# A change to a kernel

A Trainium2 kernel in raw Bass. Each change is traced through the code before it is run; then its result is given, and at the end why.

## The inputs

The reference program's inputs, by name, type and shape:

~~~text
x: float32 [625, 512]
src: int32 [10000]
dst: int32 [10000]
L0_gnn_W1: float32 [512, 512]
L0_gnn_b1: float32 [512]
L0_gnn_W2: float32 [512, 512]
L0_gnn_b2: float32 [512]
L0_ffn_gate_w: float32 [8, 512]
L0_ffn_gate_b: float32 [8]
L0_ffn_w1: float32 [8, 512, 2048]
L0_ffn_b1: float32 [8, 2048]
L0_ffn_w2: float32 [8, 2048, 512]
L0_ffn_b2: float32 [8, 512]
L1_gnn_W1: float32 [512, 512]
L1_gnn_b1: float32 [512]
L1_gnn_W2: float32 [512, 512]
L1_gnn_b2: float32 [512]
L1_ffn_gamma_norm: float32 [512]
L1_ffn_Wq_w: float32 [512, 16384]
L1_ffn_Wq_b: float32 [16384]
L1_ffn_Wkv_w: float32 [512, 2048]
L1_ffn_Wkv_b: float32 [2048]
L1_ffn_aw1_w: float32 [1024, 100]
L1_ffn_aw1_b: float32 [100]
L1_ffn_aw2_w: float32 [100, 100]
L1_ffn_aw2_b: float32 [100]
L1_ffn_wz_g1: float32 [16384]
L1_ffn_wz_w1: float32 [16384, 1024]
L1_ffn_wz_b1: float32 [1024]
L1_ffn_wz_g2: float32 [1024]
L1_ffn_wz_w2: float32 [1024, 512]
L1_ffn_wz_b2: float32 [512]
~~~

## The kernel

This version passes the check below. Parts that the changes do not touch are left out, as marked.

~~~python
import concourse.bass as bass
from concourse import mybir
from contextlib import ExitStack
import math
class Count:
    def __init__(self, sem):
        self.sem, self.n, self.at, self.seen = sem, 0, {}, set()
    def up(self, *key):
        assert key not in self.seen, key
        self.seen.add(key)
        self.n += 1
        self.at[key] = self.n
        return self.sem, 1
    def of(self, *key):
        return self.sem, self.at.get(key, 1) if Count.planning else self.at[key]
    planning = True
class Nothing:
    def then_inc(self, sem, n):
        return self
f32, f32r, f16, i32 = mybir.dt.float32, mybir.dt.float32r, mybir.dt.float16, mybir.dt.int32
ALU, ACT, AX = mybir.AluOpType, mybir.ActivationFunctionType, mybir.AxisListType
class Engine:
    def __init__(self, q):
        self.q, self.passed = q, {}
    def wait_ge(self, sem, n):
        if self.passed.get(id(sem), 0) < n:
            self.passed[id(sem)] = n
            if self.q is not None:
                self.q.wait_ge(sem, n)
    def mm(self, o, l, r, start, stop, skip=False):
        if self.q is None:
            return Nothing()
        if skip:
            return self.q.matmul(o, l, r, start=start, stop=stop, skip_group_check=True)
        return self.q.matmul(o, l, r, start=start, stop=stop)
    def tr(self, o, i, idn):
        return Nothing() if self.q is None else self.q.transpose(o, i, idn)
    def tt(self, o, a, b, op):
        return Nothing() if self.q is None else self.q.tensor_tensor(out=o, in0=a, in1=b, op=op)
# ... lines 40 to 53 left out
    def act(self, o, i, f, bias=None, scale=None, acc=None):
        if self.q is None:
            return Nothing()
        kw = {}
        if bias is not None:
            kw["bias"] = bias
        if scale is not None:
            kw["scale"] = scale
        if acc is not None:
            kw["accum_out"] = acc
        return self.q.activation(o, i, f, **kw)
    def cp(self, o, i):
        return Nothing() if self.q is None else self.q.tensor_copy(o, i)
    def rcp(self, o, i):
        return Nothing() if self.q is None else self.q.reciprocal(o, i)
    def fill(self, o, x):
        return Nothing() if self.q is None else self.q.memset(o, x)
    def reduce(self, o, i, op, negate=False):
        if self.q is None:
# ... lines 73 to 76 left out
    def stats(self, o, i):
        return Nothing() if self.q is None else self.q.bn_stats(o, i)
    def aggr(self, o, i):
        return Nothing() if self.q is None else self.q.bn_aggr(o, i)
    def iota(self, o, pattern):
        if self.q is None:
            return Nothing()
        return self.q.iota(o, pattern=pattern, base=0, channel_multiplier=0, allow_small_or_imprecise_dtypes=True)
    def select(self, o, op, fill, pattern, mult):
        if self.q is None:
            return Nothing()
        return self.q.affine_select(out=o, in_=o, compare_op=op, fill=fill, base=0, pattern=pattern, channel_multiplier=mult)
    def dma(self, dst, src):
        return Nothing() if self.q is None else self.q.dma_start(dst, src)
def program(nc, I, out):
# ... lines 92 to 95 left out
    NG, NH, L = 8, 128, 100
# ... lines 97 to 99 left out
    with ctx:
# ... lines 101 to 103 left out
        def count(name):
            counts.append(Count(sem(name)))
            return counts[-1]
        place = {}
        def at(name, shape, dt, off):
            size = 4 if dt in (f32, f32r, i32) else 2
            n = size
            for k in shape[1:]:
                n *= k
            place[name] = off + (n + 31) // 32 * 32
            assert BASE + off + n <= nc.sbuf_usable_end, (name, off, n)
            return nc.alloc_sbuf_tensor_at(name, shape, dt, offset=BASE + off)
        def after(name):
            return place[name]
        PS = ctx.enter_context(nc.psum_tensor("PS", [128, 8, 512], f32))
# ... lines 119 to 121 left out
        SM = at("SM", [128, 512], f32, after("ones"))
        bqT = at("bqT", [128, 128], f32, after("SM"))
        g1T = at("g1T", [128, 128], f32, after("bqT"))
# ... lines 125 to 159 left out
            srcs.append(I["L1_ffn_Wkv_w"][:, 512 * c:512 * c + 512].rearrange("(k p) n -> p k n", p=128))
# ... lines 161 to 167 stand in the diff
            else:
# ... lines 169 to 173 left out
        def slot_of(n):
            return n % 8 if n < NFIRST else (n - NFIRST + 2) % 4
# ... lines 176 to 182 left out
        def load(q, n):
            k, src = slot_of(n), srcs[n]
            dst = RAW[k][:, :, :] if src.shape[1] == 4 else RAW[k][:, :, :].rearrange("p a b -> p (a b)").rearrange("p (a b) -> p a b", a=src.shape[1])
            return q.dma(dst, src).then_inc(s_raw[k], 16)
# ... lines 187 to 244 left out
        R = [{k: sm(5) for k in names} | {k: sm(10) for k in ("ss", "nn", "rr")} for _ in range(2)]
# ... lines 246 to 249 left out
        def v_layernorm(q, U, c, stat, pw, done, n, x_ready):
# ... lines 251 to 259 left out
            for t in range(T5):
                q.ts(U[:, t, :], X[:, t, :], c["mv"][:, 2 * t:2 * t + 1], c["rs"][:, t:t + 1], ALU.subtract, ALU.mult).then_inc(*done.up(n, t))
# ... lines 262 to 406 left out
        def v_scaled(q, k):
# ... lines 408 to 412 left out
            for t in range(T5):
                q.wait_ge(*th_done.of(k, t))
                q.stt(TL[:, t, :], M[:, t, :], S[k][:, t:t + 1], TH[:, t, :].bitcast(f32), ALU.mult, ALU.subtract).then_inc(*tl_done.up(k, t))
# ... lines 416 to 424 left out
        def sp_gnn0(q):
# ... lines 426 to 433 left out
            q.dma(bqT[:, :], I["L1_ffn_Wq_b"]).then_inc(s_vec, 16)
# ... lines 435 to 445 left out
        def g_gnn0(q):
            q.iota(io16[:, :], [[1, 626]]).then_inc(*const.up("iota"))
            q.fill(injl[:, :], INJ[0])
            q.fill(injr[:, :], INJ[1]).then_inc(*const.up("rows"))
            q.wait_ge(*const.of("rows"))
# ... lines 451 to 476 left out
        def a_gnn0(q):
# ... lines 478 to 513 left out
            rows = a_rows(q, 0)
# ... lines 515 to 563 left out
        def v_gnn0(q):
            q.wait_ge(s_edge, 32)
            q.cp(src_f[:, :], edgi[:, 0, :]).then_inc(*edge_f.up("src"))
            q.cp(dst_m[:, :], edgi[:, 1, :]).then_inc(*edge_f.up("raw"))
            q.wait_ge(*edge_f.of("raw"))
# ... lines 569 to 599 left out
            def w_low(n, h):
                q.wait_ge(*wh_done.of(n, h))
                q.tt(WL0[n][:, 2 * h:2 * h + 2, :], RAW[slot_of(n)][:, 2 * h:2 * h + 2, :], WH0[n][:, 2 * h:2 * h + 2, :].bitcast(f32), ALU.subtract).then_inc(*wl_done.up(n, h))
# ... lines 603 to 657 left out
            rows = v_rows(q, 0)
# ... lines 659 to 683 left out
            rows = v_rows(q, 1)
# ... lines 685 to 836 left out
        HW = [at(f"HW{k}", [128, 2048], f32r, SCR + 8192 * k) for k in range(4)]
        LW = [at(f"LW{k}", [128, 2048], f32r, RAWO + 8192 * k) for k in range(8)]
# ... lines 839 to 931 left out
        def a_moe(q):
            def weights(i):
# ... lines 934 to 936 left out
                raw = moe_raw(m)
# ... lines 938 to 953 left out
            def rows(t):
# ... lines 955 to 986 left out
            def up(e, c):
                b = c % 2
                q.wait_ge(*w_used.of(8 * e + c))
                if 4 * e + c >= 2:
                    q.wait_ge(*hs_t.of(*divmod(4 * e + c - 2, 4)))
                q.act(HS[:, b, :], PS[0:CS, b, :], ACT.Copy).then_inc(*hs_done.up(e, c))
# ... lines 993 to 1042 left out
        def v_moe(q):
            def weights(i):
# ... lines 1045 to 1047 left out
                raw, lo, hi = moe_raw(m), LW[slot_of(N_MOE + m)], HW[i % 4]
# ... lines 1049 to 1123 left out
            def rest(t):
                q.wait_ge(*xfh_done.of(t))
                q.tt(XFL[:, t, :], MU[:, t, :], XFH[:, t, :].bitcast(f32), ALU.subtract).then_inc(*xfl_done.up(t))
# ... lines 1127 to 1156 left out
            def dispatch(e):
# ... lines 1158 to 1161 left out
                q.cp(sw[k][:, 0:2], PS[0:CS, 7, 0:2]).then_inc(*sw_v.up(e, "two"))
                q.wait_ge(*sw_v.of(e, "two"))
                q.tt(sw[k][:, 2:3], sw[k][:, 0:1], sw[k][:, 1:2], ALU.add).then_inc(*sw_v.up(e, "sum"))
            def gathered_T(e):
                q.wait_ge(*xg_hi.of(e))
                q.tt(XGL[:, e % 2, :], PS[:, 5, 0:4 * CS], XGH[:, e % 2, :].bitcast(f32), ALU.subtract).then_inc(*xg_lo.up(e))
            def gelu(e, c):
# ... lines 1169 to 1175 left out
                q.tt(lo, gt, hi.bitcast(f32), ALU.subtract).then_inc(*gelu_v.up(e, c, "lo"))
            def scale(e):
# ... lines 1178 to 1186 left out
                q.stt(OSL[:, k, :], OT[:, :], sw[k][:, 2:3], OS[:, k, :].bitcast(f32), ALU.mult, ALU.subtract).then_inc(*os_lo.up(e))
# ... lines 1188 to 1307 left out
            def up(e, c):
                m, b, n = 8 * e + c, c % 2, 0
                q.wait_ge(*w_lo.of(m, 1))
                q.wait_ge(*xg_lo.of(e))
                q.wait_ge(*free[b])
                for kk in range(4):
                    for (x, w) in moe_parts(m, kk):
                        i = q.mm(PS[0:CS, b, :], (XGH, XGL)[x][:, e % 2, CS * kk:CS * kk + CS], w, n == 0, n == 11)
                        n += 1
                i.then_inc(*w_used.up(m))
                free[b] = hs_done.of(e, c)
# ... lines 1319 to 1429 left out
        def v_counts(q):
            q.wait_ge(*w_used.of(chunk(6 * NE - 1)))
            for m in range(T5):
                q.wait_ge(*gch_done.of(m))
                q.tt(GCL[:, m, :], CT[:, m, :], GCH[:, m, :].bitcast(f32), ALU.subtract).then_inc(*gcl_done.up(m))
        def a_gnn1(q):
            def keys():
                q.wait_ge(*key_mm.of("a2"))
                q.act(A2H[:, :, :], PS[:, 0, 0:4 * L].rearrange("p (a b) -> p a b", a=4), ACT.Copy).then_inc(*key_a.up("a2"))
                q.wait_ge(*key_mm.of("ac"))
                q.wait_ge(s_bk, 32)
                q.act(acol[:, 0:1], PS[0:L, 1, 0:1], ACT.Identity, bias=acol[:, 0:1]).then_inc(*key_a.up("ac"))
# ... lines 1442 to 1460 left out
        def v_gnn1(q):
# ... lines 1462 to 1473 left out
            for t in range(T5):
                q.ts(GU[:, t, :], X[:, t, :], c["mv"][:, 2 * t:2 * t + 1], c["rs"][:, t:t + 1], ALU.subtract, ALU.mult).then_inc(*gm_v.up("T", t))
            for t in range(T5):
                q.wait_ge(*th_done.of("g", 0, t))
                q.tt(GTL[:, t, :], GU[:, t, :], GTH[:, t, :].bitcast(f32), ALU.subtract).then_inc(*tl_done.up("g", 0, t))
            q.wait_ge(*key_a.of("a2"))
            q.tt(A2L[:, :, :], PS[:, 0, 0:4 * L].rearrange("p (a b) -> p a b", a=4), A2H[:, :, :].bitcast(f32), ALU.subtract).then_inc(*key_v.up())
            for k in range(2):
                W = RAW[slot_of(N_GNN1 + k)]
                for h in range(2):
                    r = slice(2 * h, 2 * h + 2)
                    q.wait_ge(*gwh_done.of(k, h))
                    q.tt(GWL[k][:, r, :], W[:, r, :], GWH[k][:, r, :].bitcast(f32), ALU.subtract).then_inc(*gwl_done.up(k, h))
            q.wait_ge(s_gbias, 48)
            for f in range(4):
                q.wait_ge(*u2_hi.of("g", 0, f))
                q.tt(halves(GUL[:, f, :]), pair(f), halves(GUH[:, f, :]).bitcast(f32), ALU.subtract).then_inc(*u2_lo.up("g", 0, f))
            def low(t):
                q.wait_ge(*th_done.of("g", 1, t))
                q.tt(GTL[:, t, :], GU[:, t, :], GTH[:, t, :].bitcast(f32), ALU.subtract).then_inc(*tl_done.up("g", 1, t))
# ... lines 1494 to 1503 left out
            for f in range(4):
                q.wait_ge(*u2_hi.of("g", 1, f))
                q.tt(halves(GUL[:, f, :]), pair(f), halves(GUH[:, f, :]).bitcast(f32), ALU.subtract).then_inc(*u2_lo.up("g", 1, f))
# ... lines 1507 to 1560 left out
        cols[0] = 0
# ... lines 1562 to 1568 stand in the diff
        ZQ = at("ZQ", [128, NP], f32, after("ZS"))
        EE = [at(f"EE{k}", [P, T5, 4, L], f32, after("ZQ") + 8000 * (1 - k)) for k in range(2)]
        WQO = after("EE0")
        WQ = [[at(f"WQ{k}{p}", [128, 512], f32r, WQO + 2048 * (2 * k + p)) for p in range(2)] for k in range(2)]
        MH = at("MH", [128, 4, 4, L], f32r, after("WQ11"))
        ML = at("ML", [128, 4, 4, L], f32r, after("MH"))
        MF = [at(f"MF{k}", [128, 4, L], f32, after("ML") + 1600 * k) for k in range(2)]
# ... lines 1576 to 1582 left out
        XL = at("XL", [128, 4, NP], f32r, after("XH"))
# ... lines 1584 to 1594 stand in the diff
        XP = at("XP", [128, 4, L], f32, after("E1"))
# ... lines 1596 to 1599 left out
        CR = at("CR", [16, 4, L], f32, after("CB1"))
        U1 = at("U1", [L + 1, 626], f32, place["MH"] - 6400)
        WX = at("WX", [L, 625], f32, after("U1"))
        assert ZO <= PW and after("fU") <= after("ZL") and after("WX") <= place["gUH"] - 10048 and after("CR") <= RAWO
        OB = at("OB", [P, D], f32, CTO)
        OT1 = at("OT1", [P, 2, D], f32, after("OB"))
        assert after("OT1") <= after("KCL")
        RZ = at("RZ", [128, NP], f32, after("KCL"))
# ... lines 1608 to 1612 left out
        SQT = at("SQT", [128, 2, NP], f32, VO)
# ... lines 1614 to 1625 left out
        pool_mm, pool_a, pool_v = count("pool_mm"), count("pool_a"), count("pool_v")
        kv_mm, kc_hi, kc_lo = count("kv_mm"), count("kc_hi"), count("kc_lo")
        vc_hi, vc_lo = count("vc_hi"), count("vc_lo")
# ... lines 1629 to 1634 stand in the diff
        acc_mm, acc_v = count("acc_mm"), count("acc_v")
# ... lines 1636 to 1639 left out
        hv = ((0, 374), (374, 625))
# ... lines 1641 to 1663 stand in the diff
            r, part = (i - 8) // 2, (i - 8) % 2
            return [(r, 4 * part + m, half) for m in range(4) for half in range(2)] if 0 <= r < NH // 2 else []
        crow = nc.dram_tensor("c_rows", (NH, L), f32, kind="Internal").ap()
        def rows_of(q, j):
            if j >= 2:
                q.wait_ge(*lg_v.of(j - 2, "add", 4))
            q.dma(CB[j % 2][:, :], crow[4 * j:4 * j + 4, :].rearrange("(a h) l -> a (h l)", a=1).broadcast_to([P, 4 * L])).then_inc(s_cb[j % 2], 16)
        def sp_ffn1(q):
# ... lines 1672 to 1696 stand in the diff
            q.wait_ge(*lg_mm.of(NH // 4 - 1, 4))
# ... lines 1698 to 1704 left out
        def g_ffn1(q):
# ... lines 1706 to 1708 left out
            def piece(kind, b, k):
                src, hi, lo = piece_parts(kind, b, k)
                q.wait_ge(*ws_hi.of(kind, b, k))
                q.tt(lo, src, hi.bitcast(f32), ALU.subtract).then_inc(*ws_lo.up(kind, b, k))
            def z_(h):
                q.wait_ge(*z_hi.of(h, "sq"))
                q.wait_ge(*(z_sum.of(h - 1) if h else z_sum.of("zero")))
                q.tt(ZS[:, :], ZS[:, :], ZQ[:, :], ALU.add).then_inc(*z_sum.up(h))
            def hidden(m):
                q.wait_ge(*h1_a.of(m, "silu"))
                q.wait_ge(*z_mm.of(NH - 1))
                if m >= 2:
                    q.wait_ge(*h1_sum.of(m - 2))
                q.tt(SQT[:, m % 2, :], ACC[:, m, :], ACC[:, m, :], ALU.mult).then_inc(*h1_sq.up(m))
# ... lines 1723 to 1744 stand in the diff
                if i == LAST:
# ... lines 1746 to 1748 left out
                if i == LAST - 2:
# ... lines 1750 to 1752 left out
                    q.wait_ge(*lg_v.of(NH // 4 - 1, "add", 4))
# ... lines 1754 to 1757 left out
                if 0 <= r < NH // 2:
                    piece(1, r, 2 * part)
                    piece(1, r, 2 * part + 1)
                if i == LAST - 1:
# ... lines 1762 to 1767 left out
        def a_ffn1(q):
            def piece(kind, b, k):
# ... lines 1770 to 1777 stand in the diff
                    q.wait_ge(*lg_mm.of(NH // 4 - 1, 4))
                    q.wait_ge(*at_t.of(NH - 5))
                q.act(hi, src, ACT.Copy).then_inc(*ws_hi.up(kind, b, k))
# ... lines 1781 to 1785 left out
            def turned(t):
                q.wait_ge(*fx_t.of(t))
                q.act(XH[:, :, P * t:P * t + P], four(PS[:, FT_BANK[t], 0:500]), ACT.Copy).then_inc(*fx_hi.up(t))
            def silu(h):
                lo, hi = hv[h]
                q.wait_ge(*pool_mm.of("u1", h))
                q.wait_ge(*f_v.of("one"))
# ... lines 1793 to 1799 stand in the diff
            silu(0)
# ... lines 1801 to 1803 left out
            for h, (lo, hi) in enumerate(hv):
                q.wait_ge(*pool_v.of("wx", "max"))
                q.act(WX[:, lo:hi], PS[0:L, 4 + h, 0:hi - lo], ACT.Exp, bias=wsm[:, 2:3], acc=wsm[:, 3 + h:4 + h]).then_inc(*pool_a.up("wx", h))
            for t in range(T5):
                q.wait_ge(*pool_v.of("w", "max"))
                q.act(E1[:, t, :], PS[0:P, 6, L * t:L * t + L], ACT.Exp, bias=fm5[:, t:t + 1], acc=fs5[:, t:t + 1]).then_inc(*pool_a.up("w", t))
            q.wait_ge(*pool_mm.of("xp"))
# ... lines 1811 to 1819 stand in the diff
            def bias_rows(b):
# ... lines 1821 to 1829 stand in the diff
                q.wait_ge(*z_mm.of(h))
                if h // 2 >= 2:
                    q.wait_ge(*acc_mm.of(h // 2 - 2, 7, 1))
                q.act(halves(ZH[:, s, :]), p2, ACT.Copy, scale=g1T[:, h:h + 1]).then_inc(*z_hi.up(h, "hi"))
# ... lines 1834 to 1843 stand in the diff
                q.wait_ge(*m_v.of(h))
                if h >= 4:
                    q.wait_ge(*lg_mm.of(h // 4 - 1, 4))
                q.act(MH[:, :, h % 4, :], MF[h % 2][:, :, :], ACT.Copy).then_inc(*m_hi.up(h))
            def softmax_exp(h):
                j, c, k = h // 4, h % 4, h % 2
                q.wait_ge(*lg_v.of(j, "neg"))
                if h >= 2:
                    q.wait_ge(*sm_v.of(h - 2, "rcp"))
                for t in range(T5):
                    n = q.act(EE[j % 2][:, t, c, :], EE[j % 2][:, t, c, :], ACT.Exp, bias=mcol[j % 2][:, t, c:c + 1], scale=SC, acc=scol[k][:, t:t + 1])
                n.then_inc(*exp_a.up(h))
            def attT(h):
                q.wait_ge(*at_t.of(h))
                if h:
                    q.wait_ge(*z_mm.of(h - 1))
                q.wait_ge(*pool_v.of("at", "pad"))
                for n, (b, lo, hi) in enumerate(at_parts):
                    q.act(ATH[:, lo:hi], PS[0:L, b, 0:hi - lo], ACT.Copy).then_inc(*at_hi.up(h, n))
            def hidden(m):
                q.wait_ge(*h1_v.of(m))
                q.act(ACC[:, m, :], ACC[:, m, :], ACT.Silu, bias=miT[:, 4 + m:5 + m]).then_inc(*h1_a.up(m, "silu"))
                q.wait_ge(*h1_a.of(m, "silu"))
# ... lines 1867 to 1899 stand in the diff
                    piece(1, r, 2 * part + 1)
                if i == LAST - 1:
                    q.wait_ge(*rz_mm.of("rows"))
                    q.wait_ge(*lg_v.of(NH // 4 - 1, "add", 4))
# ... lines 1904 to 1912 left out
        def v_ffn1(q):
# ... lines 1914 to 1917 left out
            def rest(t):
                q.wait_ge(*fx_hi.of(t))
                q.tt(XL[:, :, P * t:P * t + P], four(PS[:, FT_BANK[t], 0:500]), XH[:, :, P * t:P * t + P].bitcast(f32), ALU.subtract).then_inc(*fx_lo.up(t))
            for t in range(T5):
# ... lines 1922 to 1931 left out
                q.stt(FU[:, t, :], X[:, t, :], mean, GM[:, :], ALU.subtract, ALU.mult).then_inc(*f_v.up("T", t))
# ... lines 1933 to 1936 left out
            for h, (lo, hi) in enumerate(hv):
                q.wait_ge(*pool_mm.of("wx", h))
                q.reduce(wsm[:, h:h + 1], PS[0:L, 4 + h, 0:hi - lo], ALU.max, negate=True).then_inc(*pool_v.up("wx", "max", h))
            q.wait_ge(*pool_v.of("wx", "max", 1))
            q.tt(wsm[:, 2:3], wsm[:, 0:1], wsm[:, 1:2], ALU.min).then_inc(*pool_v.up("wx", "max"))
            q.wait_ge(*pool_mm.of("w"))
            q.reduce(fm5, PS[0:P, 6, 0:500].rearrange("p (t l) -> p t l", t=T5), ALU.max, negate=True).then_inc(*pool_v.up("w", "max"))
            q.wait_ge(*pool_a.of("wx", 1))
            q.tt(wsm[:, 5:6], wsm[:, 3:4], wsm[:, 4:5], ALU.add).then_inc(*pool_v.up("wx", "sum"))
            q.wait_ge(*pool_v.of("wx", "sum"))
            q.rcp(wsm[:, 5:6], wsm[:, 5:6]).then_inc(*pool_v.up("wx", "rcp"))
            q.wait_ge(*pool_v.of("wx", "rcp"))
            q.ts(DGW[:, :], ident[0:L, 0:L], wsm[:, 5:6], 1.0 / (2 * L), ALU.mult, ALU.mult).then_inc(*pool_v.up("wx", "diag"))
            q.wait_ge(*pool_a.of("w", 4))
            q.rcp(fs5, fs5).then_inc(*pool_v.up("w", "rcp"))
            q.wait_ge(*pool_v.of("w", "rcp"))
            q.ts(fs5, fs5, 1.0 / (2 * 625), None, ALU.mult).then_inc(*pool_v.up("w", "scale"))
            q.wait_ge(*pool_v.of("w", "scale"))
            q.wait_ge(*pool_mm.of("wxt"))
            for t in range(T5):
                q.stt(W_[:, t, :], E1[:, t, :], fs5[:, t:t + 1], PS[0:P, 7, L * t:L * t + L], ALU.mult, ALU.add).then_inc(*pool_v.up("w", t))
            q.wait_ge(*pool_mm.of("xp"))
            q.cp(XP[:, 2:4, :], PS[:, 1, 0:2 * L].rearrange("p (f l) -> p f l", f=2)).then_inc(*pool_v.up("xp"))
            q.wait_ge(*pool_mm.of("cs"))
# ... lines 1961 to 1973 stand in the diff
                s = 2 * ((h // 2) % 2) + h % 2
                q.wait_ge(*z_hi.of(h, "sq"))
# ... lines 1976 to 1982 stand in the diff
                    q.wait_ge(*at_t.of(4 * j - 5))
# ... lines 1984 to 1991 left out
            def softmax_end(h):
                E, k = EE[(h // 4) % 2][:, :, h % 4, :], h % 2
                q.wait_ge(*exp_a.of(h))
                q.rcp(rcol[k], scol[k]).then_inc(*sm_v.up(h, "rcp"))
                q.wait_ge(*sm_v.of(h, "rcp"))
                q.tt(E, E, bl(rcol[k]), ALU.mult).then_inc(*sm_v.up(h, "e"))
            def att_lo(h):
                for n, (b, lo, hi) in enumerate(at_parts):
                    q.wait_ge(*at_hi.of(h, n))
                    q.tt(ATL[:, lo:hi], PS[0:L, b, 0:hi - lo], ATH[:, lo:hi].bitcast(f32), ALU.subtract).then_inc(*at_lo.up(h, n))
# ... lines 2002 to 2009 left out
            def hidden(m):
                q.wait_ge(*rz_a.of())
                q.wait_ge(*rz_v.of("pad"))
                q.wait_ge(*acc_v.of(NH // 2 - 1, m, 1))
                q.tt(ACC[:, m, :], ACC[:, m, :], RZ[:, :], ALU.mult).then_inc(*h1_v.up(m))
            def hidden_lo(m):
                q.wait_ge(*h1_a.of(m, "hi"))
                q.stt(H1L[:, m, :], ACC[:, m, :], miT[:, 12 + m:13 + m], H1H[:, m, :].bitcast(f32), ALU.mult, ALU.subtract).then_inc(*h1_lo.up(m))
            def squares(m):
                q.wait_ge(*h1_sq.of(m))
                if m == 0:
                    q.cp(SQS[:, :], SQT[:, 0, :]).then_inc(*h1_sum.up(m))
# ... lines 2022 to 2031 stand in the diff
                    for m in range(4):
# ... lines 2033 to 2036 left out
                        hidden(m + 2)
# ... lines 2038 to 2049 stand in the diff
                    q.wait_ge(*rz_mm.of("ss"))
                    q.cp(rz, PS[0:P, 1, 0:5]).then_inc(*rz_v.up("cp"))
# ... lines 2052 to 2055 left out
                    q.wait_ge(*rz_v.of("rcp"))
                    q.ts(rz, rz, float(NH * 128) ** 0.5, None, ALU.mult).then_inc(*rz_v.up("rz"))
# ... lines 2058 to 2069 stand in the diff
                    for m in range(2):
                        hidden(m)
# ... lines 2072 to 2097 left out
        def pe_ffn1(q):
# ... lines 2099 to 2119 left out
            def second(h):
                lo, hi = hv[h]
                q.wait_ge(*pool_a.of("u1", h))
                q.wait_ge(s_aw, 32)
                q.wait_ge(*(fx_lo.of(0) if h else gm_v.of(1, "x", 4)))
                q.mm(PS[0:L, 4 + h, 0:hi - lo], aw2[0:L, :], U1[0:L, lo:hi], True, True).then_inc(*pool_mm.up("wx", h))
# ... lines 2126 to 2143 left out
            q.wait_ge(*pool_a.of("wx", 1))
            q.wait_ge(*pool_v.of("wx", "diag"))
# ... lines 2146 to 2150 left out
            for t in range(T5):
                q.wait_ge(*pool_v.of("w", t))
                for f in range(4):
                    i = q.mm(PS[:, f // 2, L * (f % 2):L * (f % 2) + L], FU[:, t, 128 * f:128 * f + 128], W_[:, t, :], t == 0 and f % 2 == 0, t == 4, skip=True)
            i.then_inc(*pool_mm.up("xp"))
            q.wait_ge(*pool_a.of("wx", 0))
            for t in range(T5):
                i = q.mm(PS[0:1, 4, 0:L], ones[0:P, 0:1], W_[:, t, :], t == 0, t == 4)
            i.then_inc(*pool_mm.up("cs"))
            q.wait_ge(*pool_a.of("xp"))
            q.wait_ge(*pool_v.of("xp"))
            def keys(g):
                q.wait_ge(*landed(N_KV + g // 4))
                b, o = 2 + g // 4, L * (g % 4)
                for k in range(4):
                    q.mm(PS[:, b, o:o + L], kvw[g // 4][:, k, 128 * (g % 4):128 * (g % 4) + 128], XP[:, k, :], k == 0, False)
                q.wait_ge(*pool_v.of("cs"))
                q.wait_ge(s_kb, 16)
# ... lines 2169 to 2188 stand in the diff
                    q.wait_ge(*at_lo.of(h, 1))
                    q.wait_ge(*vc_lo.of(2 + h // 64))
                    q.wait_ge(*free[2 + half])
                    for n, (l, r) in enumerate(((VCH, ATH), (VCH, ATL), (VCL, ATH))):
                        i = q.mm(PS[:, 2 + half, 0:HALF], l[:, 128 * g:128 * g + 128], r[:, HALF * half:HALF * half + HALF], n == 0, n == 2)
# ... lines 2194 to 2212 stand in the diff
                    for (x, m) in ((XH, MH), (XL, MH), (XH, ML)):
# ... lines 2214 to 2218 left out
            def attT(h):
                q.wait_ge(*sm_v.of(h, "e"))
                q.wait_ge(*free[2])
                q.wait_ge(*free[3])
                for t in range(T5):
                    o = PS[0:L, 2, P * t:P * t + P] if t < 4 else PS[0:L, 3, 0:P]
                    i = q.tr(o, EE[(h // 4) % 2][:, t, h % 4, :], ident[0:P, 0:P])
                i.then_inc(*at_t.up(h))
                free[2], free[3] = at_lo.of(h, 0), at_lo.of(h, 1)
            def wz(r, m, half):
# ... lines 2229 to 2232 left out
                for par in range(2):
                    zs = 2 * (r % 2) + par
                    for (w, z) in ((0, ZH), (0, ZL), (1, ZH)):
# ... lines 2236 to 2240 left out
            def last(m, t):
# ... lines 2242 to 2245 left out
                for n, (l, w) in enumerate(((H1H, 0), (H1H, 1), (H1L, 0))):
# ... lines 2247 to 2276 stand in the diff
                    for t in range(T5):
# ... lines 2278 to 2282 left out
                if i == LAST - 1:
# ... lines 2284 to 2289 left out
                    j.then_inc(*rz_mm.up("rows"))
# ... lines 2291 to 2336 left out
        def _(q):
            sync_program(Engine(q))
        @block.gpsimd
        def _(q):
            gpsimd_program(Engine(q))
        @block.scalar
        def _(q):
            scalar_program(Engine(q))
        @block.vector
        def _(q):
            vector_program(Engine(q))
        @block.tensor
        def _(q):
# ... lines 2350 to 2357 left out
def kernel(**inputs):
# ... lines 2359 to 2364 left out
    for name in _INS:
# ... lines 2366 to 2370 left out
        aps[name] = nc.dram_tensor(f"in_{name}", a.shape, _mybir.dt.from_np(a.dtype), kind="ExternalInput").ap()
    turned = dict(L1_ffn_Wk_T=_np.asarray(inputs["L1_ffn_Wkv_w"])[:, :1024].T,
                  L1_ffn_bk_T=_np.asarray(inputs["L1_ffn_Wkv_b"])[:1024].reshape(8, 128).T)
    for name, a in turned.items():
        arrays[f"in_{name}"] = _np.ascontiguousarray(a)
        aps[name] = nc.dram_tensor(f"in_{name}", a.shape, _mybir.dt.from_np(a.dtype), kind="ExternalInput").ap()
    out = nc.dram_tensor("out_0", (625, 512), _mybir.dt.float32, kind="ExternalOutput").ap()
# ... lines 2378 to 2380 left out
~~~

## The check

Each version is built for the chip and then run in the instruction-level simulator with its race detector on. The run must end, and the outputs must be finite and agree with the reference within bounds. A version can fail by a data race, a semaphore race, a deadlock, NaN or inf, wrong values, a read of memory that it has not written, or a refusal by the build. The simulator fills memory that was never written with NaN and refuses most reads of bytes that still belong to an earlier tile.

## Change 1, to the kernel above

~~~diff
--- before.py
+++ after.py
@@ -161,7 +161,7 @@
         N_MOE, N_TK, N_GNN1, N_KV, NFIRST = 2, 66, 68, 70, 74
         assert len(srcs) == NFIRST
         order = {}
-        for _, kind, b in sorted([(4 * b - 1, 0, b) for b in range(32)] + [(2 * r + 6, 1, r) for r in range(64)]):
+        for _, kind, b in sorted([(4 * b - 2, 0, b) for b in range(32)] + [(2 * r + 6, 1, r) for r in range(64)]):
             order[(kind, b)] = len(srcs)
             if kind == 0:
                 srcs.append(I["L1_ffn_Wq_w"][512 * b:512 * b + 512, :].rearrange("(k p) n -> p k n", p=128))
@@ -1562,7 +1562,6 @@
         KC = at("KCL", [128, NG, 2 * L], f32r, CTO)
         KCH, KCL = KC[:, :, 0:L], KC[:, :, L:2 * L]
         CB = [at(f"CB{k}", [P, 4 * L], f32, after("KCL") + 1600 * k) for k in range(2)]
-        KCF = at("KCF", [128, NG, L], f32, after("KCL"))
         assert after("CB1") <= RAWO
         ACC = at("ACC", [128, 8, NP], f32, RAWO + 4 * 8192)
         ZS = at("ZS", [128, NP], f32, after("ACC"))
@@ -1584,11 +1583,13 @@
         VO = after("XL")
         VCH = at("VCH", [L, 1024], f32r, VO)
         VCL = at("VCL", [L, 1024], f32r, after("VCH"))
+        WQ += [[at(f"WQ{k}{p}", [128, 512], f32r, VO + 2048 * (2 * (k - 2) + p)) for p in range(2)] for k in (2, 3)]
         ATH = at("ATH", [L, NP], f32r, after("VCL"))
         ATL = at("ATL", [L, NP], f32r, after("ATH"))
         ZO = after("ATL")
         ZH = at("ZH", [128, 4, NP], f32r, ZO)
         ZL = at("ZL", [128, 4, NP], f32r, after("ZH"))
+        KCF = [at("KCF0", [128, 4, L], f32, after("KCL")), at("KCF1", [128, 4, L], f32, after("ZL") - 1600)]
         KBR = at("KBR", [1, 2048], f32, WSO)
         W_ = at("Wp", [P, T5, L], f32, after("KBR"))
         E1 = at("E1", [P, T5, L], f32, after("Wp"))
@@ -1629,6 +1630,7 @@
         ws_hi, ws_lo = count("ws_hi"), count("ws_lo")
         s_cb = [sem(f"s_cb{k}") for k in range(2)]
         m_mm, m_v, m_hi, m_lo = count("m_mm"), count("m_v"), count("m_hi"), count("m_lo")
+        m_first = count("m_first")
         lg_mm, lg_v, exp_a, sm_v = count("lg_mm"), count("lg_v"), count("exp_a"), count("sm_v")
         at_t, at_hi, at_lo = count("at_t"), count("at_hi"), count("at_lo")
         z_mm, z_hi, z_lo, z_sum = count("z_mm"), count("z_hi"), count("z_lo"), count("z_sum")
@@ -1641,23 +1643,36 @@
         at_parts = ((2, 0, 500), (3, 500, 625))
         FT_BANK = (5, 6, 7, 0, 1)
         VMIN = 1e-29 / D
+        def low_of(h):
+            return m_first.of(h) if h < 4 else m_lo.of(h)
         def four(ap):
             return ap.rearrange("p (f n) -> p f n", f=4)
         def bl(ap):
             return ap.unsqueeze(2).broadcast_to([P, T5, L])
-        def m_psum():
-            return PS[:, 0:2, 0:8 * L // 2].rearrange("p b (k w l) -> p b k w l", k=2, w=2)
+        def m_psum(h):
+            return PS[:, m_bank(h):m_bank(h) + 2, 0:8 * L // 2].rearrange("p b (k w l) -> p b k w l", k=2, w=2)
         def m_sbuf(h):
             return MF[h % 2][:, :, :].rearrange("p (b k) l -> p b k l", b=2)
+        def wq(h):
+            return WQ[h if h < 4 else h % 2]
         def piece_parts(kind, b, k):
             raw = RAW[slot_of(order[(kind, b)])][:, k, :]
             if kind == 0:
-                return raw, WQ[k % 2][0][:, :], WQ[k % 2][1][:, :]
+                return raw, wq(4 * b + k)[0][:, :], wq(4 * b + k)[1][:, :]
             w = WS[2 + b % 2] if kind == 1 else W2[b]
             return raw, w[0][:, 512 * k:512 * k + 512], w[1][:, 512 * k:512 * k + 512]
-        LAST = NH + 7
+        FIRST, LAST = 3, NH + 7
+        def head_of(i, lag):
+            h = i - lag + 1
+            if not 0 <= h < 4:
+                h = i - lag
+                if not 4 <= h < NH:
+                    return None
+            return h
         def burst_of(i):
-            return i // 4 - 1 if i % 4 == 0 and 4 <= i <= NH else None
+            return i // 4 if i % 4 == 3 and i < NH else None
+        def m_bank(h):
+            return 4 if h in (1, 3) else 0
         def wz_bank(m, half):
             return (6, 7, 4, 5)[(2 * m + half) % 4]
         def wz_todo(i):
@@ -1672,25 +1687,25 @@
             for t in range(T5):
                 q.wait_ge(*gm_v.of(1, "x", t))
             q.dma(KBR[:, :], row("L1_ffn_Wkv_b")).then_inc(s_kb, 16)
-            q.wait_ge(*kv_mm.of("V", 2))
-            load(q, NFIRST + 2)
             q.wait_ge(*kc_hi.of("rows", 0))
             q.dma(crow[0:64, :].rearrange("(g h) l -> h g l", g=4), CR[:, :, :]).then_inc(s_cr, 16)
             q.wait_ge(s_cr, 16)
             rows_of(q, 0)
+            rows_of(q, 1)
+            q.wait_ge(*kv_mm.of("V", 2))
+            load(q, NFIRST + 2)
+            q.wait_ge(*kv_mm.of("V", 3))
+            load(q, NFIRST + 3)
             q.wait_ge(*ws_lo.of(0, 0, 3))
             load(q, NFIRST + 4)
-            q.wait_ge(*kv_mm.of("V", 3))
-            load(q, NFIRST + 3)
             q.wait_ge(*kc_hi.of("rows", 1))
             q.dma(crow[64:128, :].rearrange("(g h) l -> h g l", g=4), CR[:, :, :]).then_inc(s_cr, 16)
             q.wait_ge(s_cr, 32)
-            rows_of(q, 1)
             for n in range(NFIRST + 5, len(srcs)):
                 kind, b = kind_of[n]
                 if kind == 0 and b >= 3:
                     rows_of(q, b - 1)
-                if kind == 1 and b == 62:
+                if kind == 1 and b == 61:
                     rows_of(q, NH // 4 - 1)
                 q.wait_ge(*ws_lo.of(*kind_of[n - 4], 3))
                 load(q, n)
@@ -1723,22 +1738,24 @@
             for t in range(T5):
                 q.wait_ge(*ln_stat.of(3, "e", t))
                 q.tt(ln3["rs"][:, t:t + 1], ln3["rs"][:, t:t + 1], hm[0:P, 0:1], ALU.pow).then_inc(*ln_pow.up(3, t))
-                if t < 2:
+                if t < 4:
                     piece(0, 0, t)
             def m_low(h):
                 q.wait_ge(*m_v.of(h))
                 q.wait_ge(*m_hi.of(h))
                 q.tt(ML[:, :, h % 4, :], MF[h % 2][:, :, :], MH[:, :, h % 4, :].bitcast(f32), ALU.subtract).then_inc(*m_lo.up(h))
-            for i in range(LAST + 1):
-                if 0 <= i - 6 < NH:
-                    z_(i - 6)
-                if 2 <= i + 1 < NH:
-                    piece(0, (i + 1) // 4, (i + 1) % 4)
-                if i < NH:
-                    m_low(i)
-                if i == 4:
+            piece(0, 1, 0)
+            for i in range(FIRST, LAST + 1):
+                if i == 5:
                     q.wait_ge(*kv_mm.of("K", 7))
                     q.fill(ZS[:, :], 0.0).then_inc(*z_sum.up("zero"))
+                h = head_of(i, 6)
+                if h is not None:
+                    z_(h)
+                if i + 2 < NH:
+                    piece(0, (i + 2) // 4, (i + 2) % 4)
+                if i + 1 < NH:
+                    m_low(i + 1)
                 if NH + 1 <= i < NH + 3:
                     for k in range(4):
                         piece(2, i - NH - 1, k)
@@ -1770,8 +1787,8 @@
                 n = order[(kind, b)]
                 src, hi, lo = piece_parts(kind, b, k)
                 q.wait_ge(*landed(n))
-                if kind == 0 and 4 * b + k >= 2:
-                    q.wait_ge(*m_mm.of(4 * b + k - 2))
+                if kind == 0 and b:
+                    q.wait_ge(*m_mm.of(4 * b + k - (4 if b == 1 and k < 2 else 2)))
                 if kind == 1 and b >= 2:
                     q.wait_ge(*acc_mm.of(b - 2, 7, 1))
                 if kind == 2:
@@ -1793,7 +1810,7 @@
                 q.act(U1[0:L, lo:hi], PS[0:L, 2 + h, 0:hi - lo], ACT.Silu, bias=acol[:, 0:1]).then_inc(*pool_a.up("u1", h))
             for t in range(T5):
                 normed(t)
-                if t < 2:
+                if t < 4:
                     piece(0, 0, t)
                 if t:
                     turned(t - 1)
@@ -1811,9 +1828,9 @@
             q.act(XP[:, 0:2, :], PS[:, 0, 0:2 * L].rearrange("p (f l) -> p f l", f=2), ACT.Copy).then_inc(*pool_a.up("xp"))
             def keys(b):
                 q.wait_ge(*kv_mm.of("K", 4 * b + 3))
-                q.act(KCF[:, 4 * b:4 * b + 4, :], four(PS[:, 2 + b, 0:4 * L]), ACT.Copy).then_inc(*kc_hi.up(b, "f"))
+                q.act(KCF[b][:, :, :], four(PS[:, 2 + b, 0:4 * L]), ACT.Copy).then_inc(*kc_hi.up(b, "f"))
                 q.wait_ge(*kc_hi.of(b, "f"))
-                q.act(KCH[:, 4 * b:4 * b + 4, :], KCF[:, 4 * b:4 * b + 4, :], ACT.Copy).then_inc(*kc_hi.up(b))
+                q.act(KCH[:, 4 * b:4 * b + 4, :], KCF[b][:, :, :], ACT.Copy).then_inc(*kc_hi.up(b))
             def values(c):
                 q.wait_ge(*kv_mm.of("V", c))
                 q.act(VCH[:, 512 * c - 1024:512 * c - 512], PS[0:L, 4 + c, :], ACT.Copy).then_inc(*vc_hi.up(c))
@@ -1821,9 +1838,8 @@
                 q.wait_ge(*kv_mm.of("rows", b))
                 if b:
                     q.wait_ge(s_cr, 16)
-                q.act(CR[:, :, :], four(PS[0:16, 5 + b, 0:4 * L]), ACT.Copy).then_inc(*kc_hi.up("rows", b))
+                q.act(CR[:, :, :], four(PS[0:16, 6, 0:4 * L]), ACT.Copy).then_inc(*kc_hi.up("rows", b))
             keys(0)
-            values(2)
             def z_(h):
                 s = 2 * ((h // 2) % 2) + h % 2
                 p2 = PS[:, 2:4, 0:HALF]
@@ -1834,10 +1850,10 @@
                 q.wait_ge(*(z_sum.of(h - 1) if h else z_sum.of("zero")))
                 q.act(halves(ZQ[:, :]), p2, ACT.Square).then_inc(*z_hi.up(h, "sq"))
             def m_(h):
-                two = m_psum()
+                two = m_psum(h)
                 q.wait_ge(*m_mm.of(h))
                 if h >= 2:
-                    q.wait_ge(*m_lo.of(h - 2))
+                    q.wait_ge(*low_of(h - 2))
                     q.wait_ge(*m_hi.of(h - 2))
                 q.act(m_sbuf(h), two[:, :, :, 1, :], ACT.Copy).then_inc(*m_hi.up(h, "b"))
             def m_high(h):
@@ -1867,33 +1883,43 @@
                 q.wait_ge(*ws_lo.of(2, 1, 3))
                 q.wait_ge(*ws_lo.of(1, NH // 2 - 1, 3))
                 q.act(H1H[:, m, :], ACC[:, m, :], ACT.Copy, scale=miT[:, 12 + m:13 + m]).then_inc(*h1_a.up(m, "hi"))
-            for i in range(LAST + 1):
-                if 0 <= i - 6 < NH:
-                    z_(i - 6)
-                if 2 <= i + 1 < NH:
-                    piece(0, (i + 1) // 4, (i + 1) % 4)
-                if i < NH:
-                    m_(i)
+            m_(0)
+            bias_rows(0)
+            for h in range(1, 4):
+                m_(h)
+                m_high(h - 1)
+            m_high(3)
+            piece(0, 1, 0)
+            keys(1)
+            for i in range(FIRST, LAST + 1):
+                h = head_of(i, 6)
+                if h is not None:
+                    z_(h)
+                if i + 2 < NH:
+                    piece(0, (i + 2) // 4, (i + 2) % 4)
+                if i + 1 < NH:
+                    m_(i + 1)
                 if NH + 1 <= i < NH + 3:
                     for k in range(4):
                         piece(2, i - NH - 1, k)
-                if i == 4:
-                    values(3)
+                if i == 7:
                     bias_rows(1)
-                if 0 <= i - 4 < NH:
-                    softmax_exp(i - 4)
-                if i < NH:
-                    m_high(i)
-                if i == 0:
-                    bias_rows(0)
+                h = head_of(i, 4)
+                if h is not None:
+                    softmax_exp(h)
+                if i + 1 < NH:
+                    m_high(i + 1)
                 if i == 3:
-                    keys(1)
+                    values(2)
                 if i == LAST:
                     for m in range(4):
                         hidden(m + 2)
                     continue
-                if 0 <= i - 5 < NH:
-                    attT(i - 5)
+                h = head_of(i, 5)
+                if h is not None:
+                    attT(h)
+                if i == 4:
+                    values(3)
                 r, part = (i - 6) // 2, (i - 6) % 2
                 if 0 <= r < NH // 2:
                     piece(1, r, 2 * part)
@@ -1961,13 +1987,12 @@
             q.cp(CSR[:, :], PS[0:1, 4, 0:L]).then_inc(*pool_v.up("cs"))
             def keys(b):
                 q.wait_ge(*kc_hi.of(b))
-                q.tt(KCL[:, 4 * b:4 * b + 4, :], KCF[:, 4 * b:4 * b + 4, :], KCH[:, 4 * b:4 * b + 4, :].bitcast(f32), ALU.subtract).then_inc(*kc_lo.up(b))
+                q.tt(KCL[:, 4 * b:4 * b + 4, :], KCF[b][:, :, :], KCH[:, 4 * b:4 * b + 4, :].bitcast(f32), ALU.subtract).then_inc(*kc_lo.up(b))
             def values(c):
                 vs = slice(512 * c - 1024, 512 * c - 512)
                 q.wait_ge(*vc_hi.of(c))
                 q.tt(VCL[:, vs], PS[0:L, 4 + c, :], VCH[:, vs].bitcast(f32), ALU.subtract).then_inc(*vc_lo.up(c))
             keys(0)
-            values(2)
             q.fill(ATH[:, 625:NP].bitcast(f32), 0.0)
             q.fill(ATL[:, 625:NP].bitcast(f32), 0.0).then_inc(*pool_v.up("at", "pad"))
             def z_(h):
@@ -1976,7 +2001,7 @@
                 q.stt(halves(ZL[:, s, :]), PS[:, 2:4, 0:HALF], g1T[:, h:h + 1], halves(ZH[:, s, :]).bitcast(f32), ALU.mult, ALU.subtract).then_inc(*z_lo.up(h))
             def m_full(h):
                 q.wait_ge(*m_hi.of(h, "b"))
-                q.tt(m_sbuf(h), m_psum()[:, :, :, 0, :], m_sbuf(h), ALU.add).then_inc(*m_v.up(h))
+                q.tt(m_sbuf(h), m_psum(h)[:, :, :, 0, :], m_sbuf(h), ALU.add).then_inc(*m_v.up(h))
             def burst(j):
                 q.wait_ge(s_cb[j % 2], 16 * (j // 2 + 1))
                 if j >= 2:
@@ -2022,10 +2047,19 @@
                 else:
                     q.wait_ge(*h1_sum.of(m - 1))
                     q.tt(SQS[:, :], SQS[:, :], SQT[:, m % 2, :], ALU.add).then_inc(*h1_sum.up(m))
-            for i in range(LAST + 1):
+            def first_low(h):
+                q.wait_ge(*m_hi.of(h))
+                q.tt(ML[:, :, h, :], MF[h % 2][:, :, :], MH[:, :, h, :].bitcast(f32), ALU.subtract).then_inc(*m_first.up(h))
+            for h in range(4):
+                m_full(h)
+                if h:
+                    first_low(h - 1)
+            first_low(3)
+            for i in range(FIRST, LAST + 1):
                 todo = wz_todo(i)
-                if 0 <= i - 6 < NH:
-                    z_(i - 6)
+                h = head_of(i, 6)
+                if h is not None:
+                    z_(h)
                 if burst_of(i) is not None:
                     burst(burst_of(i))
                 if i == LAST:
@@ -2038,12 +2072,10 @@
                     continue
                 for a in todo[:1]:
                     wz(*a)
-                if i < NH:
-                    m_full(i)
-                if i == 3:
+                if i + 1 < NH:
+                    m_full(i + 1)
+                if i == 4:
                     keys(1)
-                if i == 4:
-                    values(3)
                 for a in todo[1:4]:
                     wz(*a)
                 if i == LAST - 2:
@@ -2058,12 +2090,16 @@
                     q.fill(RZ[:, 625:NP], 0.0).then_inc(*rz_v.up("pad"))
                 for a in todo[4:5]:
                     wz(*a)
-                if 0 <= i - 5 < NH:
-                    att_lo(i - 5)
+                h = head_of(i, 5)
+                if h is not None:
+                    att_lo(h)
                 for a in todo[5:7]:
                     wz(*a)
-                if 0 <= i - 4 < NH:
-                    softmax_end(i - 4)
+                h = head_of(i, 4)
+                if h is not None:
+                    softmax_end(h)
+                if i in (3, 4):
+                    values(i - 1)
                 for a in todo[7:]:
                     wz(*a)
                 if i == LAST - 1:
@@ -2169,20 +2205,20 @@
                 q.mm(PS[:, b, o:o + L], KBR[:, 128 * g:128 * g + 128], CSR[:, :], False, True).then_inc(*kv_mm.up("K", g))
             def values(c):
                 q.wait_ge(*landed(N_KV + c))
+                q.wait_ge(*(kc_hi.of("rows", 0) if c == 2 else pool_v.of("w", 4)))
                 for k in range(4):
                     q.mm(PS[0:L, 4 + c, :], XP[:, k, :], kvw[c][:, k, :], k == 0, False)
                 q.mm(PS[0:L, 4 + c, :], CSR[:, :], KBR[:, 512 * c:512 * c + 512], False, True).then_inc(*kv_mm.up("V", c))
             def bias_rows(b):
                 q.wait_ge(*kc_hi.of(b, "f"))
-                if b:
-                    q.wait_ge(*vc_lo.of(2))
+                q.wait_ge(*(vc_lo.of(2) if b else pool_a.of("w", 4)))
                 for g in range(4 * b, 4 * b + 4):
-                    i = q.mm(PS[0:16, 5 + b, L * (g % 4):L * (g % 4) + L], bqT[:, 16 * g:16 * g + 16], KCF[:, g, :], True, True)
+                    i = q.mm(PS[0:16, 6, L * (g % 4):L * (g % 4) + L], bqT[:, 16 * g:16 * g + 16], KCF[b][:, g % 4, :], True, True)
                 i.then_inc(*kv_mm.up("rows", b))
             for g in range(4):
                 keys(g)
-            values(2)
-            free = {0: pool_a.of("xp"), 1: pool_v.of("xp"), 2: kc_hi.of(0, "f"), 3: kc_hi.of(1, "f"), 4: pool_v.of("cs"), 5: kc_hi.of("rows", 0), 6: kc_hi.of("rows", 1), 7: vc_lo.of(3)}
+            bias_rows(0)
+            free = {0: pool_a.of("xp"), 1: pool_v.of("xp"), 2: kc_hi.of(0, "f"), 3: kc_hi.of(1, "f"), 4: pool_v.of("cs"), 5: pool_a.of("wx", 1), 6: kc_hi.of("rows", 1), 7: vc_lo.of(3)}
             def z_(h):
                 g = h // 16
                 for half in range(2):
@@ -2194,19 +2230,19 @@
                 i.then_inc(*z_mm.up(h))
                 free[2] = free[3] = z_lo.of(h)
             def m_(h):
-                g, w = h // 16, WQ[h % 2]
+                g, w, b0 = h // 16, wq(h), m_bank(h)
                 q.wait_ge(*ws_lo.of(0, h // 4, h % 4))
                 q.wait_ge(*kc_lo.of(g // 4))
-                q.wait_ge(*free[0])
-                q.wait_ge(*free[1])
+                q.wait_ge(*free[b0])
+                q.wait_ge(*free[b0 + 1])
                 for k in range(4):
-                    b, o = k // 2, 2 * L * (k % 2)
+                    b, o = b0 + k // 2, 2 * L * (k % 2)
                     q.mm(PS[:, b, o:o + 2 * L], w[0][:, 128 * k:128 * k + 128], KC[:, g, :], True, False, skip=True)
                     i = q.mm(PS[:, b, o:o + L], w[1][:, 128 * k:128 * k + 128], KCH[:, g, :], False, True, skip=True)
                 i.then_inc(*m_mm.up(h))
-                free[0] = free[1] = m_v.of(h)
+                free[b0] = free[b0 + 1] = m_v.of(h)
             def burst(j):
-                q.wait_ge(*m_lo.of(4 * j + 3))
+                q.wait_ge(*low_of(4 * j + 3))
                 for t in range(T5):
                     b, n = 4 + t % 2, 0
                     q.wait_ge(*free[b])
@@ -2247,30 +2283,38 @@
                     i = q.mm(PS[0:P, 2 + t, :], l[:, m, P * t:P * t + P], W2[m // 4][w][:, 512 * (m % 4):512 * (m % 4) + 512], m == 0 and n == 0, m == 7 and n == 2)
                 if m == 7:
                     i.then_inc(*o_mm.up(t))
-            for i in range(LAST + 1):
+            m_(0)
+            m_(1)
+            keys(4)
+            m_(2)
+            keys(5)
+            m_(3)
+            keys(6)
+            keys(7)
+            for i in range(FIRST, LAST + 1):
                 todo = wz_todo(i)
-                if 0 <= i - 6 < NH:
-                    z_(i - 6)
+                h = head_of(i, 6)
+                if h is not None:
+                    z_(h)
                 if burst_of(i) is not None:
                     burst(burst_of(i))
-                if i == 4:
-                    values(3)
+                if i + 1 < NH:
+                    m_(i + 1)
+                if i == 3:
+                    values(2)
+                if i == 6:
                     bias_rows(1)
-                if i < NH:
-                    m_(i)
-                if i == 0:
-                    bias_rows(0)
-                if 1 <= i < 4:
-                    for g in ((4, 5), (6,), (7,))[i - 1]:
-                        keys(g)
                 if i == LAST:
                     for a in todo:
                         wz(*a)
                     continue
                 for a in todo[:4]:
                     wz(*a)
-                if 0 <= i - 5 < NH:
-                    attT(i - 5)
+                h = head_of(i, 5)
+                if h is not None:
+                    attT(h)
+                if i == 4:
+                    values(3)
                 if i == LAST - 2:
                     q.wait_ge(*z_sum.of(NH - 1))
                     q.wait_ge(*free[1])
~~~

### Trace

1. Hunks in order.
- `order`: kind-0 key 4b-1 becomes 4b-2 (load sequence).
- `KCF` split: `KCF0` at after("KCL"), 1600 bytes; `KCF1` in the last 1600 bytes of `ZL`.
- `WQ` gains entries 2 and 3 at VO..VO+8192, over `VCH`/`VCL`.
- New semaphore `m_first`; helpers `low_of`, `wq`, `head_of`, `m_bank`; `burst_of` is one trip earlier.
- SP: rows 0 and 1 early, loads +2, +3, +4 in order, rows 31 before (1,61).
- GpSimd, ACT, Vector, PE: five pieces in the prologue, heads 0-3 peeled, loop from i=3, `m_` one head ahead, `values`, `keys`, `bias_rows` moved; banks 4/5 for heads 1 and 3, bank 6 for both `bias_rows`.

2. Load order. Sorted: +0 (0,0), +1 (0,1), +2 (0,2), +3 (1,0), +4 (1,1), +5 (0,3), +6 (1,2), +7 (1,3), +8 (0,4), +9 (1,4). Slots (n-NFIRST+2)%4: 2,3,0,1,2,3,0,1,2,3. N_KV+2=72 and 73 use slots 0 and 1, so `load(q, NFIRST + 2)` after V2 and +3 after V3 match. +4 reuses slot 2 after `ws_lo.of(0, 0, 3)`. First uses on ACT: +2 and +3 at i=6, +4 at 8, +5 at 10. The loop load of +9 (needed at 14) waits for (0,3), whose last piece is at i=13; +6 (needed at 10) waits for (0,2), ending at i=9. The pattern repeats every four trips, so no cycle.

3. Rows. `rows_of(j)` for j=2..30 precedes load (0,j+1); 31 precedes (1,61). Burst 31 runs at i=127. Would SP reach it in time? Load (1,60) waits for (1,57), ending at i=121; `rows_of(31)` waits for lg_v(29), a burst at i=119. Reached before 127. For burst 2 at i=11, SP needs `kc_hi("rows",1)`, made by ACT at i=7, from PE at i=6. Closed.

4. `KCF0` shares bytes with `CB0`. Can `rows_of(0)` overwrite it while Vector `keys(0)` reads? PE now issues `bias_rows(0)` before `m_(0)`, so the PE side alone does not order this. ACT runs `m_(0)` first, which waits m_mm(0), and PE `m_(0)` waits `kc_lo.of(g // 4)`. Only then does ACT raise `kc_hi("rows",0)`. Vector's and PE's reads are ordered. `CB1` no longer overlaps `KCF`, so early `rows_of(1)` is free, and rows 4-7 lie in crow[0:64].

5. `KCF1`: `ZL` is 10048 bytes, slot 3 starts at 7536, `KCF1` at 8448, so only slot 3 collides. Slot 3 is first written by Vector `z_(3)`. head_of(i,6): i=5,6,7,8 give 0-3, 9 gives None, 10 gives 4. PE reads `KCF1` at i=6, before its `z_(3)` at i=8, and Vector waits z_hi(3,"sq"), behind z_mm(3). Vector `keys(1)` at i=4 comes before Vector's `at_lo(3,1)`, which PE's `z_(3)` waits for, so the same wait covers it. `FU` may overlap, but ACT `keys(1)` waits K 7, later in PE order than "xp". Closed.

6. `WQ` reuse. h=4 waits m_mm(0), h=5 m_mm(1), h=6 m_mm(4), h=7 m_mm(5); `wq` gives WQ0, WQ1, WQ0, WQ1. Each names the last reader. `wq(4*b+k)` and PE `wq(h)` agree.

7. WQ2/WQ3 against V. `VCH` for c=2 is VO..VO+2048, that is WQ20; c=3 is WQ21; `VCL` is WQ30 and WQ31. ACT writes after V2/V3, issued by PE after `m_(3)`; the Trainium skill says matmuls complete in program order. GpSimd's low halves are ordered through ws_lo into PE. `ATH` starts at VO+8192. Closed.

8. Is VO..VO+8192 free when pieces 2 and 3 are split in the layernorm phase? `assert ZO <= PW` places the buffers at `PW` at or beyond ZO. `U1` starts at place["MH"]-6400; `place` stores ends, so this is MH's start, not WQ. ACT reaches piece 2 after `turned(0)`, behind a PE transpose. Where `gUH`, `GM` and the normalised tile lie is left out, so this stays an unseen point.

9. Peeled heads. ACT: m_0, rows 0, m_1, high_0, m_2, high_1, m_3, high_2, high_3. Vector: full_0, full_1, low_0, full_2, low_1, full_3, low_2, low_3. ACT `m_(2)` waits m_first(0), which needs m_hi(0), issued earlier on ACT. Vector `full_1` needs only ACT `m_(1)`. `m_(3)` waits m_first(1), after full_2, which needs ACT `m_(2)`. No cycle. `low_of(3)` is m_first(3); h=6 waits m_lo(4), and GpSimd makes m_lo for 4..127 at i=3..126. One engine raises each counter.

10. Banks. `m_(1)` waits pool_v("cs") for bank 4 and pool_a("wx",1) for bank 5; the "wx" exponentials follow `pool_v.of("wx","max")`, so Vector's reads are included. `m_(2)` waits m_v(0), `m_(3)` m_v(1), `m_(4)` m_v(2), burst 0 on 4/5 m_v(3). m_v follows ACT's "b" read. Bank 6: `bias_rows(0)` waits pool_a("w",4), itself after Vector's max; `values(2)` waits kc_hi("rows",0); `bias_rows(1)` waits vc_lo(2); wz waits kc_hi("rows",1). Bank 7: `values(3)` waits pool_v("w",4), the last read of wxt. Banks 2/3: attT(0) waits kc_hi(0,"f") and kc_hi(1,"f").

11. Loop, i=3. PE: burst 0, m_4, values 2. Vector: burst 0, full_4, end 0, values 2. ACT: piece(0,1,1), m_4, exp 0, high_4 (waits lg_mm(0,4)), values 2. Every wait has an earlier producer. i=4: PE m_5, attT 0, values 3; ACT exp 1, high_5, attT 0, values 3; Vector full_5, keys 1, att_lo 0, end 1, values 3. i=5: GpSimd fills `ZS` after K 7, before z_0; ACT waits it without blocking GpSimd, whose earlier work needs ACT only through i=4.

12. Lag shift. Softmax 0-3 at i=3-6, 4 at i=8; attT 0-3 at 4-7, 4 at 9. Burst 1 at i=7 precedes exp 4. Burst j at 4j+3 waits at_t(4j-5), done at PE trip 4j (7 for j=2), so `EE` and `mcol` are free. wz r=0 at i=8 has z 0,1 from i=5,6; r=1 at 10 has z 2,3. Head 4 at i=10 waits acc_mm(0,7,1), produced at i=9.

13. Staging buffers. `XP` and `KBR` are last read by `values(3)` at i=4; ACT waits V3 there before piece(1,0) at i=6. `EE0` starts past the eight RAW slots (RAWO+65920 against 65536); `EE1` is written at i=7, after K 7.

14. End. `m_` stops at i=126 with head 127, burst 31 is at 127; kind-2 pieces at 129 and 130 wait lg_mm(31,4) and at_t(123), PE trips 127 and 128. z_(127) remains at 133. Closed.

15. Weighing: no printed line shows a failure. The riskiest new access is the early write of WQ2/WQ3 at VO; its later overlap with V is closed by `kv_mm.of("V", c)` behind `m_(3)`, while its earlier overlap rests on left-out placements. The `CB0`/`KCF0` overlap closes through ACT's `m_(0)`. The forecast is that the version passes.

Verdict before the run: it passes the check (chance of passing: 79 in 100).

### Result

The version passed the check.

## Why change 1 passed

A near version deadlocked:

~~~text
DeadlockException: Deadlock detected!
simulate(): machine quiescent with 48 timeline(s) still parked — deadlock:
  core 0 I-16402: parked on SemWait { wait: SyncWait { sync_type: semaphore, id: 209, ant_name: Some("kc_hi"), wait_mode: sem_ge_imm, wait_value: Some(4), wait_reg: None }, receive_overhead_ns: 29 }
  core 0 I-3226: parked on SemWait { wait: SyncWait { sync_type: semaphore, id: 226, ant_name: Some("at_t"), wait_mode: sem_ge_imm, wait_value: Some(1), wait_reg: None }, receive_overhead_ns: 4 }
[cut]
~~~

From that version to this one:

~~~diff
--- before.py
+++ after.py
@@ -1891,4 +1891,5 @@
             m_high(3)
             piece(0, 1, 0)
+            keys(1)
             for i in range(FIRST, LAST + 1):
                 h = head_of(i, 6)
@@ -1920,6 +1921,4 @@
                 if i == 4:
                     values(3)
-                if i == 5:
-                    keys(1)
                 r, part = (i - 6) // 2, (i - 6) % 2
                 if 0 <= r < NH // 2:
@@ -2076,5 +2075,5 @@
                 if i + 1 < NH:
                     m_full(i + 1)
-                if i == 6:
+                if i == 4:
                     keys(1)
                 for a in todo[1:4]:
@@ -2292,4 +2291,5 @@
             m_(3)
             keys(6)
+            keys(7)
             for i in range(FIRST, LAST + 1):
                 todo = wz_todo(i)
@@ -2303,6 +2303,4 @@
                 if i == 3:
                     values(2)
-                if i == 5:
-                    keys(7)
                 if i == 6:
                     bias_rows(1)
~~~

The easiest place to break is the first transpose. PE's `attT(0)`, at i=4, waits on `free[2]` and `free[3]`, and the latter starts as `kc_hi.of(1, "f")`. ACT raises that in `keys(1)`, after `q.wait_ge(*kv_mm.of("K", 4 * b + 3))`, which is K 7 from PE. Here PE issues `keys(7)` and ACT runs `keys(1)` before the loop, so both producers precede `attT(0)` on their own queues.

The near version had PE's `keys(7)` and ACT's `keys(1)` at i=5. On ACT, `kc_hi` counts `keys(0)` as 1 and 2, `bias_rows(0)` as 3 and `keys(1)` "f" as 4. The message shows a wait for `kc_hi` at 4 and another for `at_t` at 1. It names no engines, but these values fit PE in `attT(0)` and ACT in its own `attT(0)`. PE could not reach `keys(7)` until ACT passed `keys(1)`. ACT could not reach `keys(1)` until PE finished the transpose, and `keys(1)` needed K 7 as well.

The deciding rule comes from the code: an engine program that blocks in `wait_ge` issues nothing later, so each producer must precede, in program order, any wait that leads back to it. The message confirms it. The near version was not run on a chip, and neither was this one.

The trace in hindsight. The forecast was right. Step 10 named the decisive wait, `attT(0)` on `kc_hi(1,"f")`. Step 11 wrote "Every wait has an earlier producer" of i=3, which is true, and for i=4 only listed `attT 0`; the trace never wrote out the chain `keys(7)`, ACT `keys(1)`, `attT(0)`. The trace ranked the WQ2/WQ3 overlap first, and the near run shows that the nearer danger was this order. Step 8 rested on left-out placements; the pass settles for the simulator that pieces 2 and 3 could be written early at `VO`.

To carry over. When work is moved between a prologue and a software-pipelined loop across several engines, take each initial `free[...]` entry and follow its producer back through every engine, checking that each link is issued before the first wait on that bank.
